# A change to a kernel

A Trainium2 kernel in raw Bass. Each change is traced through the code before it is run; then its result is given, and at the end why.

## The inputs

The reference program's inputs, by name, type and shape:

~~~text
x: float32 [32, 56, 128]
ctx_1024: float32 [32, 1500, 128]
L0_attn_Wq: float32 [128, 128]
L0_attn_Wkv: float32 [64, 128]
L0_attn_Wproj: float32 [128, 128]
L0_xattn_Wqkv: float32 [384, 128]
L0_xattn_Wout: float32 [128, 128]
L0_xattn_b_out: float32 [128]
L0_xattn_Wgate: float32 [128, 128]
L0_xattn_b_gate: float32 [128]
L0_xattn_gamma: float32 [128]
L0_xattn_beta: float32 [128]
L0_ffn_w_router: float32 [128, 8]
L0_ffn_b_router: float32 [8]
L0_ffn_w1: float32 [8, 128, 512]
L0_ffn_b1: float32 [8, 512]
L0_ffn_w2: float32 [8, 512, 128]
L0_ffn_b2: float32 [8, 128]
~~~

## The kernel

This version passes the check below. Parts that the changes do not touch are left out, as marked.

~~~python
from contextlib import ExitStack
import numpy as np
import concourse.bass as bass
from concourse import mybir
F32 = mybir.dt.float32
F32R = mybir.dt.float32r
U32 = mybir.dt.uint32
BF16 = mybir.dt.bfloat16
I32 = mybir.dt.int32
ALU = mybir.AluOpType
ACT = mybir.ActivationFunctionType
AX = mybir.AxisListType
B, T, D = 32, 56, 128
S = 1500
NH, HD = 16, 8
NKV = 4
N = B * T
TP = 2 * T
NT = N // TP
CH = 125
NC = S // CH
KB = 500
NB = S // KB
HQ = NH * T
NP = B // 2
HALF = HQ // 2
GH = 4
NG = NH // GH
GC = GH * T
VH = 2
NMX = HQ // 128
E, F, TOPK = 8, 512, 2
CAP = max(1, int(1.25 * N / E))
SLOTS = E * CAP
NQ = SLOTS // TP
FAR = 2 * SLOTS
PART = 64
NOWHERE = 4 * N
WHOLE = 1.5 * 2 ** 23
FT = F // 128
EPS_LN = 1e-5
EPS_NORM = 1e-6
VW = HD + 1
VROW = NH * VW + 14
NGRP = 4
BARRED = 1024
VAR_STEPS = 4
RSTD_STEPS = 5
BIAS_LEN = 128
HAT = 13
QC = 3
CQ = NC // QC
BQ = NC // 4
W_COLS = [("qk", D + NKV * HD), ("v", NKV * HD), ("proj", D), ("xq", D), ("xqp", D), ("xk", D),
          ("xv", D), ("out", D), ("gate", D), ("gamma", 1), ("beta", 1), ("b_out", D), ("b_gate", D),
          ("router", E), ("b_router", E)]
C_COLS = [("ident", 128), ("causal", T), ("mask8", NH // 2), ("mask16", NH), ("mask4", GH), ("cosq", T), ("sinq", T),
          ("cosa", HD), ("sina", HD), ("before", TP), ("ones", TP), ("iota", E), ("slot", E),
          ("edge", NQ + 1), ("within", TP), ("high", TOPK * NT), ("low", TOPK * NT)]
def columns(cols):
    at, out = 0, {}
    for name, n in cols:
        out[name] = (at, at + n)
        at += n
    return out, at
W_AT, W_N = columns(W_COLS)
C_AT, C_N = columns(C_COLS)
def strided(ap, dims, off=0):
    return bass.AP(ap.tensor, ap.offset + off, [list(ap.ap[0])] + [list(d) for d in dims])
def positive(eng, sem, value):
    if not isinstance(value, int) or value > 0:
        eng.wait_ge(sem, value)
class Own:
    def __init__(self, eng, sem):
        self.eng, self.sem, self.n = eng, sem, 0
    def mark(self, ins):
        ins.then_inc(self.sem, 1)
        self.n += 1
    def settle(self):
        self.eng.wait_ge(self.sem, self.n)
    def link(self, ins):
        self.mark(ins)
        self.settle()
class Core:
    def __init__(self, nc, ctx):
        self.nc, self.ctx = nc, ctx
    def sb(self, name, shape, dt=F32):
        return self.ctx.enter_context(self.nc.sbuf_tensor(name, shape, dt))
    def sem(self, name):
        return self.ctx.enter_context(self.nc.semaphore(name))
# ... lines 91 to 109 left out
PIECE = NC // NB
CTX_GOT = 16 * NB
CONTEXT_ARRAYS = ("stats", "apart", "square", "mean", "scaled", "rstd", "shift")
CONTEXT_SIGNALS = ("stats_made", "var_made", "rstd_made", "xn_made")
# ... lines 114 to 139 left out
def normalise_chunk(act, at, n, half, c):
    if c == 0:
        act.wait_ge(at["rstd_made"], RSTD_STEPS * (n + 1))
    x = at["xin"][0:CH, half, c, :]
    act.activation(x, x, ACT.Identity, bias=at["shift"][:, c:c + 1], scale=at["rstd"][:, c:c + 1])\
       .then_inc(at["xn_made"], 1)
def self_attention(nc, psum, wt, ct, x1, xq_split, start, tables, ins):
    x_rows, x_cols, wpack, cpack, ctx_in, rope, hats, nodes = ins
    hat_dram, node_dram = tables
    W = lambda n: wt[:, W_AT[n][0]:W_AT[n][1]]
    C = lambda n: ct[:, C_AT[n][0]:C_AT[n][1]]
    ident = C("ident")
    NQK = D + NKV * HD
    NHK = NH + NKV
    GT = NT // NGRP
    GN = GT * TP
    LANE = NKV * VW
    with ExitStack() as ctx:
# ... lines 158 to 214 left out
        BANKS = ((6, 7), (0, 1), (2, 3), (4, 5))
# ... lines 216 to 219 left out
        def _(sp):
            wide = W_AT["v"][1]
            sp.dma_start(wt[:, 0:wide], wpack[:, 0:wide]).then_inc(got_wq, 16)
            sp.dma_start(ct[:], cpack).then_inc(got_c, 16)
            sp.dma_start(node32[:], nodes).then_inc(table_got, 16)
            sp.dma_start(hat32[:], hats).then_inc(table_got, 16)
            sp.dma_start(wt[:, wide:], wpack[:, wide:]).then_inc(got_w, 16)
            sp.dma_start(xr[:], x_rows.rearrange("(t p) d -> p t d", p=TP)).then_inc(got_r, 16)
            for n in range(2):
                for r in range(NB):
                    piece = slice(PIECE * r, PIECE * (r + 1))
                    sp.dma_start(start["xin"][:, n, piece, :], ctx_in[n, :, piece]).then_inc(start["ctx_got"][n], 16)
            sp.dma_start(start["tab"][:], rope).then_inc(start["tab_got"], 16)
            sp.wait_ge(table_made, 2)
            sp.dma_start(hat_dram, hatr[:].bitcast(F32)).then_inc(table_put, 16)
            sp.dma_start(node_dram, noder[:].bitcast(F32)).then_inc(table_put, 16)
            for g in range(NGRP):
                sp.wait_ge(q_split, g + 1)
                few = slice(2 * GT * g, 2 * GT * (g + 1))
                for c in range(NG):
                    rows = slice(32 * c, 32 * c + 32)
                    for part, src in ((0, q_hi[rows, group(g)]), (1, q_lo[rows, g % 2, :])):
                        sp.dma_start(xq_split[part, few, :, c, :].rearrange("b r t -> r b t"),
                                     src.bitcast(F32).rearrange("r (b t) -> r b t", t=T)).then_inc(q_stored[g % 2], 16)
            for s in q_stored:
                sp.wait_ge(s, 16 * NG * NGRP)
            sp.wait_ge(table_put, 32)
# ... lines 247 to 270 left out
            def scores(n):
                pe.wait_ge(spread, n + 1)
                if n % GT == 0:
                    pe.wait_ge(kT_out, n // GT + 1)
                if n < 2:
                    pe.wait_ge(sq_out, n + 2)
                    pe.wait_ge(v_out, 2 * (n + 2))
                if n == 0:
                    pe.wait_ge(rounded, 1)
                    pe.wait_ge(padded, 1)
                if n >= 2:
                    pe.wait_ge(e_made, n - 1)
                i = n % GT
                for h in range(2):
                    for r in range(2):
                        at = (2 * i + r) * T
                        pe.matmul(psum[64 * r:64 * r + 64, 2 * (n % 2) + h, 0:HALF],
                                  kT[64 * h:64 * h + 64, (n // GT) % 2, at:at + 64],
                                  qbd[64 * h:64 * h + 64, n % 2, r, :, :], start=True, stop=False,
                                  skip_group_check=True)
                for h in range(2):
                    for r in range(2):
                        mm = pe.matmul(psum[64 * r:64 * r + 64, 2 * (n % 2) + h, 0:HALF],
                                       cr[64 * h:64 * h + T, 64 * h:64 * h + 64],
                                       strided(cr[64 * h:64 * h + T, 128:128 + T], [[0, NH // 2], [1, T]]),
                                       start=False, stop=True, skip_group_check=True)
                mm.then_inc(s_made, 1)
# ... lines 298 to 320 left out
            def turn_y(g):
                pe.wait_ge(y_made, 2 * (g + 1))
                for i in range(GT):
                    mm = pe.transpose(psum[:, 6, i * TP:(i + 1) * TP], y[:, g % 2, i, :], ident[0:TP, 0:TP])
                mm.then_inc(yT_made, 1)
            def output(g):
                pe.wait_ge(yT_out, g + 1)
                for i in range(GT):
                    mm = pe.matmul(psum[0:TP, 6, i * D:(i + 1) * D], yT[:, i * TP:(i + 1) * TP], W("proj"),
                                   start=True, stop=True)
                mm.then_inc(pr_made, 1)
            def turn_xn(g):
                pe.wait_ge(xn_made, GT * (g + 1))
                for i in range(GT):
                    mm = pe.transpose(psum[:, 7, i * TP:(i + 1) * TP], xn[:, i, :], ident[0:TP, 0:TP])
                mm.then_inc(xnT_made, 1)
            def queries(g, part):
                pe.wait_ge(xnT_out, g + 1)
                name, bank = (("xq", 7), ("xqp", 6))[part]
                pe.matmul(psum[:, bank, 0:GN], W(name), xnT[:], start=True, stop=True).then_inc(q_made, 1)
# ... lines 341 to 409 left out
            def queries_out(g):
                act.wait_ge(d_made, 2 * g + 1)
                if g >= 2:
                    act.wait_ge(spread, GT * (g - 1))
                act.copy(qT[:, g % 2, :], psum[:, 6, 0:GN]).then_inc(qT_out, 1)
            def exponential(n):
                act.wait_ge(s_made, n + 1)
                if n >= 3:
                    act.wait_ge(o_made, n - 2)
                act.activation(prob[:, n % 3, :].rearrange("p (a c) -> p a c", a=2),
                               psum[:, 2 * (n % 2):2 * (n % 2) + 2, 0:HALF], ACT.Exp,
                               scale=HD ** -0.5).then_inc(e_made, 1)
# ... lines 422 to 428 left out
            def yT_copy(g):
                act.wait_ge(yT_made, g + 1)
                if g:
                    act.wait_ge(pr_made, g)
                act.copy(yT[:], psum[:, 6, 0:GN]).then_inc(yT_out, 1)
# ... lines 434 to 448 left out
            def high_part(g):
                act.wait_ge(q_summed, g + 1)
                act.copy(q_hi[:, group(g)], q_sum[:, g % 2, :]).then_inc(q_rounded, 1)
            def lengths(first, beyond):
                act.wait_ge(nrm_in, beyond)
                act.activation(nrm[:, 1, first:beyond, :], nrm[:, 0, first:beyond, :], ACT.Sqrt).then_inc(nrm_out, 1)
# ... lines 455 to 496 left out
            def turned_part(g):
                dve.wait_ge(qk_out, g + 1)
                if g >= 2:
                    dve.wait_ge(d_made, 2 * (g - 1))
                own.mark(dve.tensor_tensor(heads(t1, g % 2), heads(qk, g),
                                           strided(C("cosa")[0:TP], [[0, GT * NHK], [1, HD]]), ALU.mult))
            def squares(g):
                dve.wait_ge(sq_out, g + 1)
                dve.tensor_reduce(nrm[:, 0, g, :], heads(sq, g), AX.X, ALU.add).then_inc(nrm_in, 1)
            def both_parts(g):
                dve.wait_ge(sin_made, 2 * (g + 1))
                own.settle()
                own.mark(dve.tensor_tensor(flat(t1, g % 2), flat(t1, g % 2), flat(t2, g % 2), ALU.add))
            def inverse(first, beyond):
                dve.wait_ge(nrm_out, 1 if first == 0 else 2)
                own.link(dve.tensor_scalar(nrm[:, 2, first:beyond, :], nrm[:, 1, first:beyond, :], EPS_NORM, None,
                                           ALU.add))
                own.link(dve.reciprocal(nrm[:, 0, first:beyond, :], nrm[:, 2, first:beyond, :]))
            def unit(g):
                own.settle()
                dve.tensor_tensor(heads(t1, g % 2), heads(t1, g % 2), strided(nrm[:, 0, g, :], [[1, GT * NHK], [0, HD]]),
                                  ALU.mult).then_inc(qn_made, 1)
            def keys_out(g):
                dve.wait_ge(d_made, 2 * g + 2)
                if g >= 2:
                    dve.wait_ge(s_made, GT * (g - 1))
                dve.tensor_copy(kT[:, g % 2, 0:GN], psum[:, 7, 0:GN]).then_inc(kT_out, 1)
# ... lines 524 to 567 left out
            def low_part(g):
                dve.wait_ge(q_rounded, g + 1)
                if g >= 2:
                    dve.wait_ge(q_stored[g % 2], 32 * NG)
                dve.tensor_tensor(q_lo[:, g % 2, :], q_sum[:, g % 2, :], q_hi[:, group(g)].bitcast(F32), ALU.subtract)\
                   .then_inc(q_split, 1)
# ... lines 574 to 590 left out
            turned_part(3)
            both_parts(3)
            unit(3)
            normalise(0)
            keys_out(2)
            first_norm(0)
            normalise(1)
            keys_out(3)
            first_norm(1)
            rotate_queries(0)
            low_part(0)
            dve.wait_ge(start["ctx_got"][0], CTX_GOT)
            for c in range(NC):
                dve.bn_stats(start["stats"][:, c, :], start["xin"][0:CH, 0, c, :]).then_inc(start["stats_made"], 1)
            variance(dve, start, 0)
            normalise(2)
            first_norm(2)
            rotate_queries(1)
            low_part(1)
            normalise(3)
            first_norm(3)
            rotate_queries(2)
            low_part(2)
            rotate_queries(3)
            low_part(3)
        @block.gpsimd
        def _(pool):
            pool.memset(start["vx"][:], 1.0)
            for m, value in enumerate((1.0 / D, -0.5)):
                pool.memset(start["whole"][:, m, :], value).then_inc(whole_made, 1)
            for m, value in enumerate((EPS_LN, -0.5)):
                pool.memset(known[:, m, :], value).then_inc(known_made, 1)
            pool.wait_ge(got_c, 16)
            own = Own(pool, own_p)
            def deviations(g):
                var, r, s2 = mv[:, :, 1], dev[:, g % 2, :], second[:, g % 2, :]
                a, b = work[:, 0, :], work[:, 1, :]
                if g == 0:
                    pool.wait_ge(known_made, 2)
                if g >= 2:
                    pool.wait_ge(xn_made, GT * (g - 1))
                pool.wait_ge(var_made, GT * (g + 1))
                own.link(pool.tensor_tensor(a, var, known[:, 0, :], ALU.add))
                pool.tensor_tensor(r, a, known[:, 1, :], ALU.pow).then_inc(dev_made, 1)
                pool.wait_ge(dev_made, g + 1)
                own.link(pool.tensor_tensor(a, var, r, ALU.mult))
                own.link(pool.tensor_tensor(b, a, r, ALU.mult))
                own.link(pool.tensor_tensor(a, b, known[:, 0, :], ALU.add))
                pool.tensor_tensor(s2, a, known[:, 1, :], ALU.pow).then_inc(second_made, 1)
            def swapped(g):
                pool.wait_ge(qk_out, g + 1)
                for a in range(2):
                    lo, hi = 4 * a, 4 - 4 * a
                    pool.tensor_tensor(heads(t2, g % 2)[:, :, lo:lo + 4], heads(qk, g)[:, :, hi:hi + 4],
                                       strided(C("sina")[0:TP], [[0, GT * NHK], [1, 4]], lo), ALU.mult)\
                        .then_inc(sin_made, 1)
            swapped(0)
            swapped(1)
            for n in range(NP):
                g, i = divmod(n, GT)
                if i == 0:
                    pool.wait_ge(qT_out, g + 1)
                if n >= 2:
                    pool.wait_ge(s_made, n - 1)
                at = 2 * i * T
                pool.tensor_tensor(qbd[:, n % 2, :, :, :],
                                   strided(qT[:, g % 2, at:at + TP], [[T, 2], [0, NH // 2], [1, T]]),
                                   strided(C("mask8"), [[0, 2], [1, NH // 2], [0, T]]), ALU.mult).then_inc(spread, 1)
                if n in (1, 3):
                    if n == 3:
                        pool.wait_ge(qn_made, 2)
                    else:
                        pool.wait_ge(qn_made, 1)
                    swapped(2 + n // 2)
                if n in (9, 13):
                    deviations((n - 9) // 4)
            deviations(2)
            deviations(3)
            pool.wait_ge(whole_made, 2)
            inverse_deviation(pool, start, 0)
def cross_attention(nc, psum, wt, ct, xq_split, tables, o_dram, start, ctx_in):
    hat_dram, node_dram = tables
    C = lambda n: ct[:, C_AT[n][0]:C_AT[n][1]]
    ident = C("ident")
    NVG = NH // VH
    OC = VH * T
    with ExitStack() as ctx:
        k = Core(nc, ctx)
        xin, tab, vx, qh, ctx_got, tab_got = (start[n] for n in ("xin", "tab", "vx", "qh", "ctx_got", "tab_got"))
        stats = start["stats"]
        stats_made, rstd_made, xn_made = (start[n] for n in ("stats_made", "rstd_made", "xn_made"))
        W = lambda n: wt[:, W_AT[n][0]:W_AT[n][1]]
        xT = k.sb("b_xT", [128, 2, S])
        kt = k.sb("b_kt", [128, NB, 2, KB])
        khi = k.sb("b_khi", [128, 2, S], F32R)
        klo = k.sb("b_klo", [128, 2, S], F32R)
        stack = k.sb("b_stack", [128, 2, NG, S], F32R)
        qs = k.sb("b_qs", [96, 2, NG, T])
        qstack = k.sb("b_qstack", [97 + 2 * HAT, 2, QC, NG, GC], F32R)
        qmax = k.sb("b_qmax", [128, 2, NH, T], F32R)
        prob = k.sb("b_prob", [CH, 4, HQ])
        mx = k.sb("b_mx", [128, NMX, NB])
        mx1 = k.sb("b_mx1", [128, NMX])
        mneg = k.sb("b_mneg", [NMX, 128], F32R)
        o_sb = k.sb("b_o", [128, 2 * VH, 2, T])
        q_got = [k.sem("b_q_even"), k.sem("b_q_odd")]
        stack_got = [k.sem("b_stack_even"), k.sem("b_stack_odd")]
        m_got = [k.sem("b_m_even"), k.sem("b_m_odd")]
        o_put = k.sem("b_o_put")
        bias_got = [[k.sem(f"b_bias_{b}_{j}") for j in range(QC)] for b in ("even", "odd")]
        hat_put = k.sem("b_hat_put")
        xT_made, xT_out, k_made, k_rot, k_crossed, k_turned, k_sum, k_hi, k_split = (
            k.sem("b_xT_made"), k.sem("b_xT_out"), k.sem("b_k_made"), k.sem("b_k_rot"), k.sem("b_k_crossed"),
            k.sem("b_k_turned"), k.sem("b_k_sum"), k.sem("b_k_hi"), k.sem("b_k_split"))
        v_made, v_out = k.sem("b_v_made"), k.sem("b_v_out")
        qm_made, qk_made = k.sem("b_qm_made"), k.sem("b_qk_made")
        g_made, g_red, g_max, gT_made, m_made = (k.sem("b_g_made"), k.sem("b_g_red"), k.sem("b_g_max"),
                                                 k.sem("b_gT_made"), k.sem("b_m_made"))
        s_made, e_made, pv_made, o_out = k.sem("b_s_made"), k.sem("b_e_made"), k.sem("b_pv_made"), k.sem("b_o_out")
        block = ctx.enter_context(nc.Block())
        BV, BX, BK = 4, 5, 6
        NU = NB * NMX
        UNIT_AT = 5
        UNITS = (1, 2, 2, 2) * NB
        assert sum(UNITS) == NU
        VALUES_AT = (3, 5, 7)
        FIRST, LAST = 2, 27
        def periods(eng, period):
            for p in range(-4, FIRST):
                period(0, p)
            with eng.Fori(FIRST // 2, (LAST + 1) // 2) as i:
                period(i, 0)
                period(i, 1)
            for p in range(LAST + 1, B):
                period(0, p)
        def live(i, n):
            return not isinstance(i, int) or 0 <= n < B
        def later(i, n):
            return live(i, n) and (not isinstance(i, int) or n > 0)
        def seq(i, n):
            return 2 * i + n
        def pair(i, n):
            return i + n // 2
        def units(p, c):
            n, at = (p + 2, c - UNIT_AT) if c >= UNIT_AT else (p + 1, c + NC - UNIT_AT)
            return n, range(sum(UNITS[:at]), sum(UNITS[:at + 1]))
        @block.sync
        def _(sp):
            def bias(n, c):
                row = 32 * (c // BQ)
                sp.dma_start(qstack[97:97 + 2 * HAT, n % 2, c % QC, :, :].rearrange("p g c -> p (g c)").bitcast(F32),
                             node_dram[row:row + 2 * HAT, (c % BQ) * HQ:(c % BQ + 1) * HQ])\
                  .then_inc(bias_got[n % 2][c % QC], 16)
            def first_rows():
                for b in range(2):
                    for g in range(NG):
                        sp.dma_start(stack[96:97 + 2 * HAT, b, g, :].bitcast(F32), hat_dram).then_inc(hat_put, 16)
                for n in range(2):
                    for c in range(QC):
                        bias(n, c)
            def next_context(i, n, r):
                positive(sp, xT_made, NB * (seq(i, n) - 2) + r + 1)
                piece = slice(PIECE * r, PIECE * (r + 1))
                sp.dma_start(xin[:, n % 2, piece, :], ctx_in[seq(i, n), :, piece]).then_inc(ctx_got[n % 2], 16)
            def next_queries(i, n):
                positive(sp, qk_made, QC * (seq(i, n) - 1))
                for row, part in ((0, 0), (1, 1), (2, 0)):
                    sp.dma_start(qs[32 * row:32 * row + 32, n % 2, :, :], xq_split[part, seq(i, n)])\
                      .then_inc(q_got[n % 2], 16)
            def stack_keys(i, n, g):
                if g == 0:
                    sp.wait_ge(k_split, NB * (seq(i, n) + 1))
                    positive(sp, s_made, NC * (seq(i, n) - 1))
                for row, part in ((0, khi), (1, khi), (2, klo)):
                    sp.dma_start(stack[32 * row:32 * row + 32, n % 2, g, :].bitcast(F32),
                                 part[32 * g:32 * g + 32, n % 2, :].bitcast(F32)).then_inc(stack_got[n % 2], 16)
            def negated_maxima(i, n):
                sp.wait_ge(m_made, seq(i, n) + 1)
                for j in range(QC):
                    sp.dma_start(qstack[96:97, n % 2, j, :, :].rearrange("p g c -> p (g c)").bitcast(F32),
                                 mneg[:].bitcast(F32)).then_inc(m_got[n % 2], 16)
            def sums(i, n):
                sp.wait_ge(o_out, seq(i, n) + 1)
                sp.dma_start(o_dram[pair(i, n)], o_sb[:]).then_inc(o_put, 16)
            def period(i, p):
                if isinstance(i, int) and p == -1:
                    first_rows()
                if live(i, p + 4) and (not isinstance(i, int) or p + 4 >= 2):
                    for r in range(NB):
                        next_context(i, p + 4, r)
                for c in range(NC):
                    if live(i, p) and (c + QC < NC or live(i, p + 2)):
                        sp.wait_ge(s_made, NC * seq(i, p) + c + 1)
                        bias(p, (c + QC) % NC)
                    if c in (2, 4, 6, 8) and live(i, p + 1):
                        stack_keys(i, p + 1, c // 2 - 1)
                    if c == 8 and live(i, p + 1):
                        negated_maxima(i, p + 1)
                    if c == 7 and live(i, p + 2):
                        next_queries(i, p + 2)
                    if c == 3 and (p - 1) % 2 and live(i, p - 1):
                        sums(i, p - 1)
            periods(sp, period)
            sums(0, B - 1)
            sp.wait_ge(o_put, 16 * B // 2)
        @block.tensor
        def _(pe):
            def values(i, n, c):
                positive(pe, e_made, NC * seq(i, n) + c + 1)
                if c == 0:
                    pe.wait_ge(v_out, NB * (seq(i, n) + 1))
                    positive(pe, o_out, seq(i, n))
                for half in range(NVG // 4):
                    for j in range(4):
                        g = 2 * j + half
                        mm = pe.matmul(psum[32 * j:32 * j + 32, BV, half * OC:(half + 1) * OC],
                                       vx[:, n % 2, c, VH * VW * g:VH * VW * g + 32],
                                       prob[:, c % 4, OC * g:OC * (g + 1)],
                                       start=(c == 0 and half == 0), stop=(c == NC - 1), skip_group_check=True)
                mm.then_inc(pv_made, 1)
            def scores(i, n, c):
                if c == 0 and n == 0 and isinstance(i, int):
                    pe.wait_ge(hat_put, 16 * 2 * NG)
                if c == 0:
                    pe.wait_ge(stack_got[n % 2], 16 * 3 * NG * (pair(i, n) + 1))
                    pe.wait_ge(qk_made, QC * (seq(i, n) + 1))
                    pe.wait_ge(m_got[n % 2], 16 * QC * (pair(i, n) + 1))
                pe.wait_ge(bias_got[n % 2][c % QC], 16 * (CQ * pair(i, n) + c // QC + 1))
                positive(pe, e_made, NC * seq(i, n) + c - 1)
                for g in range(NG):
                    mm = pe.matmul(psum[0:CH, 2 * (c % 2) + g // 2, GC * (g % 2):GC * (g % 2 + 1)],
                                   stack[0:97 + 2 * HAT, n % 2, g, c * CH:(c + 1) * CH],
                                   qstack[:, n % 2, c % QC, g, :], start=True, stop=True)
                mm.then_inc(s_made, 1)
            def turn(i, n, r):
                pe.wait_ge(xn_made, NC * seq(i, n) + PIECE * (r + 1))
                if r == 0:
                    positive(pe, k_crossed, NB * seq(i, n))
                else:
                    pe.wait_ge(xT_out, NB * seq(i, n) + r)
                for c in range(PIECE):
                    mm = pe.transpose(psum[:, BX, c * CH:(c + 1) * CH], xin[0:CH, n % 2, PIECE * r + c, :],
                                      ident[0:CH, 0:CH])
                mm.then_inc(xT_made, 1)
            def keys(i, n, r):
                if r == 0:
                    pe.wait_ge(xT_out, NB * (seq(i, n) + 1))
                if r == 1:
                    positive(pe, v_out, NB * (seq(i, n) - 1) + 1)
                if r == 2:
                    positive(pe, v_out, NB * seq(i, n))
                if r:
                    pe.wait_ge(k_crossed, NB * seq(i, n) + r)
                pe.matmul(psum[:, BX, 0:KB], W("xk"), xT[:, n % 2, r * KB:(r + 1) * KB],
                          start=True, stop=True).then_inc(k_made, 1)
            def vals(i, n, r):
                if r == 2:
                    pe.wait_ge(m_made, seq(i, n) + 1)
                elif not isinstance(i, int) or n + 1 < B:
                    pe.wait_ge(k_crossed, NB * (seq(i, n) + 1) + r + 1)
                elif r == 1:
                    pe.wait_ge(v_out, NB * seq(i, n) + 1)
                for c in range(PIECE):
                    at = (PIECE * r + c) * CH
                    mm = pe.matmul(psum[0:CH, BX, c * D:(c + 1) * D], xT[:, n % 2, at:at + CH], W("xv"),
                                   start=True, stop=True)
                mm.then_inc(v_made, 1)
            def maxima(i, n, j):
                r, m = divmod(j, NMX)
                if m == 0:
                    pe.wait_ge(k_hi, NB * seq(i, n) + r + 1)
                if j == 0:
                    pe.wait_ge(qm_made, seq(i, n) + 1)
                positive(pe, g_red, NU * seq(i, n) + j - 1)
                pe.matmul(psum[:, BK + (seq(0, n) * NU + j) % 2, 0:KB],
                          qmax[:, n % 2, :, :].rearrange("p h q -> p (h q)")[:, 128 * m:128 * (m + 1)],
                          khi[:, n % 2, r * KB:(r + 1) * KB], start=True, stop=True).then_inc(g_made, 1)
            def period(i, p):
                for c in range(NC):
                    if live(i, p):
                        scores(i, p, c)
                    n, js = units(p, c)
                    for j in js:
                        if live(i, n):
                            maxima(i, n, j)
                    if c in (0, 4, 8) and live(i, p + 2):
                        keys(i, p + 2, c // 4)
                    if c in VALUES_AT and live(i, p + 1):
                        vals(i, p + 1, VALUES_AT.index(c))
                    if c >= 9 and live(i, p + 3):
                        turn(i, p + 3, c - 9)
                    if c == 6 and live(i, p + 1):
                        pe.wait_ge(g_max, seq(i, p + 1) + 1)
                        pe.wait_ge(v_out, NB * seq(i, p + 1) + 2)
                        pe.transpose(psum[0:NMX, BX, 0:128], mx1[:], ident).then_inc(gT_made, 1)
                    for d in (2, 1):
                        if c == 0 and live(i, p - 1):
                            values(i, p - 1, NC - d)
                        if c and c % 2 == 0 and live(i, p):
                            values(i, p, c - d)
            periods(pe, period)
            values(0, B - 1, NC - 2)
            values(0, B - 1, NC - 1)
        @block.scalar
        def _(act):
            def out(i, n):
                act.wait_ge(pv_made, NC * (seq(i, n) + 1))
                if n % 2 == 0:
                    positive(act, o_put, 16 * pair(i, n))
                act.copy(o_sb[:, :, n % 2, :], psum[:, BV, 0:2 * OC].rearrange("p (c t) -> p c t", t=T))\
                   .then_inc(o_out, 1)
            def round_keys(i, n, r):
                act.wait_ge(k_sum, NB * seq(i, n) + r + 1)
                if r == 0:
                    positive(act, stack_got[n % 2], 16 * 3 * NG * pair(i, n))
                    positive(act, g_made, NU * (seq(i, n) - 1))
                act.copy(khi[:, n % 2, r * KB:(r + 1) * KB], kt[:, r, 0, :]).then_inc(k_hi, 1)
            NORM_AT = (2, 2, 4, 4, 4, 5, 6, 6, 8, 8, 9, 10)
            def period(i, p):
                for c in range(NC):
                    if live(i, p):
                        act.wait_ge(s_made, NC * seq(i, p) + c + 1)
                        positive(act, pv_made, NC * seq(i, p) + c - 3)
                        act.activation(prob[:, c % 4, :].rearrange("p (a c) -> p a c", a=2),
                                       psum[0:CH, 2 * (c % 2):2 * (c % 2) + 2, 0:HALF], ACT.Exp).then_inc(e_made, 1)
                    if c == 1 and live(i, p - 1):
                        out(i, p - 1)
                    if c in VALUES_AT and live(i, p + 1):
                        r, n = VALUES_AT.index(c), p + 1
                        act.wait_ge(v_made, NB * seq(i, n) + r + 1)
                        if r == 0:
                            positive(act, pv_made, NC * (seq(i, n) - 1))
                        act.copy(vx[:, n % 2, PIECE * r:PIECE * (r + 1), 0:NH * VW]
                                 .rearrange("p c (h d) -> p c h d", h=NH)[:, :, :, 0:HD],
                                 psum[0:CH, BX, 0:512].rearrange("p (c h d) -> p c h d", c=PIECE, h=NH))\
                           .then_inc(v_out, 1)
                    if c >= 9 and live(i, p + 3):
                        r, n = c - 9, p + 3
                        act.wait_ge(xT_made, NB * seq(i, n) + r + 1)
                        if r == 0:
                            positive(act, v_made, NB * (seq(i, n) - 1))
                            positive(act, k_made, NB * (seq(i, n) - 1))
                        act.activation(xT[:, n % 2, r * KB:(r + 1) * KB], psum[:, BX, 0:KB], ACT.Identity,
                                       bias=W("beta"), scale=W("gamma")).then_inc(xT_out, 1)
                    for t in range(NC):
                        if NORM_AT[t] == c and later(i, p + 3):
                            normalise_chunk(act, start, seq(i, p + 3), (p + 3) % 2, t)
                    if c in (3, 7, 11) and live(i, p + 2):
                        round_keys(i, p + 2, c // 4)
            periods(act, period)
            out(0, B - 1)
        @block.vector
        def _(dve):
            partner = [f // HD * HD + (f % HD + HD // 2) % HD for f in range(32)]
            def reduce(i, n, j):
                r, m = divmod(j, NMX)
                dve.wait_ge(g_made, NU * seq(i, n) + j + 1)
                if j == 0:
                    positive(dve, g_max, seq(i, n))
                dve.tensor_reduce(mx[:, m, r:r + 1], psum[:, BK + (seq(0, n) * NU + j) % 2, 0:KB], AX.X, ALU.max)\
                   .then_inc(g_red, 1)
            def rotate(i, n, r):
                t, rope = kt[:, r, :, :], tab[:, :, r * KB:(r + 1) * KB]
                dve.wait_ge(k_made, NB * seq(i, n) + r + 1)
                positive(dve, k_split, NB * (seq(i, n) - 1) + r + 1)
                dve.tensor_tensor(t[:, 0, :], psum[:, BX, 0:KB], rope[:, 0, :], ALU.mult).then_inc(k_rot, 1)
                dve.stream_shuffle(mask=partner, out=t[:, 1, :], in_=psum[:, BX, 0:KB]).then_inc(k_crossed, 1)
            def statistics(i, n, first):
                if first == 0:
                    dve.wait_ge(ctx_got[n % 2], CTX_GOT * (pair(i, n) + 1))
                    positive(dve, rstd_made, RSTD_STEPS * seq(i, n))
                for c in (first, first + 1):
                    dve.bn_stats(stats[:, c, :], xin[0:CH, n % 2, c, :]).then_inc(stats_made, 1)
            def negate(i, n):
                dve.wait_ge(gT_made, seq(i, n) + 1)
                positive(dve, m_got[(n - 1) % 2], 16 * QC * (pair(i, n - 1) + 1))
                dve.tensor_scalar(mneg[:], psum[0:NMX, BX, 0:128], -1.0, None, ALU.mult)\
                   .then_inc(m_made, 1)
            STATS_AT = (3, 3, 5, 6, 7, 9)
            def period(i, p):
                for c in range(NC):
                    n, js = units(p, c)
                    for j in js:
                        if live(i, n):
                            reduce(i, n, j)
                    if c in (0, 4, 8) and live(i, p + 2):
                        rotate(i, p + 2, c // 4)
                    if c == 4 and live(i, p + 1):
                        dve.wait_ge(g_red, NU * (seq(i, p + 1) + 1))
                        dve.tensor_reduce(mx1[:], mx[:], AX.X, ALU.max).then_inc(g_max, 1)
                    if c == 6 and live(i, p + 1):
                        negate(i, p + 1)
                    for t in range(NC // 2):
                        if STATS_AT[t] == c and later(i, p + 4):
                            statistics(i, p + 4, 2 * t)
                    if c == 9 and later(i, p + 4):
                        variance(dve, start, seq(i, p + 4))
            dve.wait_ge(tab_got, 16)
            periods(dve, period)
        @block.gpsimd
        def _(pool):
            mask4 = C("mask4")
            def spread_max(i, n):
                positive(pool, g_made, NU * (seq(i, n) - 1))
                at = seq(i, n) * T
                pool.tensor_tensor(qmax[:, n % 2, :, :], strided(qh[:, bass.ds(at, T)].bitcast(F32), [[0, NH], [1, T]]),
                                   strided(C("mask16"), [[1, NH], [0, T]]), ALU.mult).then_inc(qm_made, 1)
            def spread(i, n, j):
                if j == 0:
                    positive(pool, s_made, NC * (seq(i, n) - 1))
                    pool.wait_ge(q_got[n % 2], 48 * (pair(i, n) + 1))
                pool.tensor_tensor(qstack[0:96, n % 2, j, :, :].rearrange("p g (h q) -> p g h q", h=GH),
                                   strided(qs[:, n % 2, :, :], [[T, NG], [0, GH], [1, T]]),
                                   strided(mask4[0:96], [[0, NG], [1, GH], [0, T]]), ALU.mult).then_inc(qk_made, 1)
            def add_turned(i, n, r):
                t = kt[:, r, :, :]
                pool.wait_ge(k_crossed, NB * seq(i, n) + r + 1)
                pool.tensor_tensor(t[:, 1, :], t[:, 1, :], tab[:, 1, r * KB:(r + 1) * KB], ALU.mult)\
                    .then_inc(k_turned, 1)
                pool.wait_ge(k_turned, NB * seq(i, n) + r + 1)
                pool.tensor_tensor(t[:, 0, :], t[:, 0, :], t[:, 1, :], ALU.add).then_inc(k_sum, 1)
            def low_keys(i, n, r):
                cols = slice(r * KB, (r + 1) * KB)
                pool.wait_ge(k_hi, NB * seq(i, n) + r + 1)
                pool.tensor_tensor(klo[:, n % 2, cols], kt[:, r, 0, :], khi[:, n % 2, cols].bitcast(F32),
                                   ALU.subtract).then_inc(k_split, 1)
            def period(i, p):
                if live(i, p + 1):
                    low_keys(i, p + 1, 2)
                if later(i, p + 3):
                    inverse_deviation(pool, start, seq(i, p + 3))
                if live(i, p + 2):
                    add_turned(i, p + 2, 0)
                if live(i, p + 1):
                    spread(i, p + 1, 0)
                    spread(i, p + 1, 1)
                if live(i, p + 2):
                    add_turned(i, p + 2, 1)
                    low_keys(i, p + 2, 0)
                if live(i, p + 1):
                    spread(i, p + 1, 2)
                if live(i, p + 2):
                    add_turned(i, p + 2, 2)
                    low_keys(i, p + 2, 1)
                if live(i, p + 3):
                    spread_max(i, p + 3)
            periods(pool, period)
def mix_and_experts(nc, psum, wt, ct, x1, o_dram, tokens, made, ins, out):
    w1, b1, w2, b2 = ins
    token_rows = tokens.rearrange("(n t p) d -> p n t d", n=TOPK, p=TP)
    made_rows = made.rearrange("(n t p) d -> p n t d", n=TOPK, p=TP)
    W = lambda n: wt[:, W_AT[n][0]:W_AT[n][1]]
    C = lambda n: ct[:, C_AT[n][0]:C_AT[n][1]]
    ident = C("ident")
    OC = VH * T
    SEG = N // 4
    with ExitStack() as ctx:
        k = Core(nc, ctx)
        o = k.sb("c_o", [128, NT, 2 * VH, TP])
        att = k.sb("c_att", [TP, NT, D])
        gated = k.sb("c_gated", [TP, NT, D])
        x2 = k.sb("c_x2", [TP, NT, D])
        cT = k.sb("c_cT", [128, N])
        x2T = cT
        rden = k.sb("c_rden", [TP, 2, 2 * NH])
        mv = k.sb("c_mv", [TP, NT, 2])
        stats = k.sb("c_stats", [TP, NT, 6])
        rstd = k.sb("c_rstd", [TP, 2, NT])
        rt = k.sb("c_rt", [TP, 8, NT, E])
        col = k.sb("c_col", [TP, 2, NT])
        top = k.sb("c_top", [TP, NT, 8])
        topi = k.sb("c_topi", [TP, NT, 8], U32)
        topf = k.sb("c_topf", [TP, NT, 8])
        rowf = k.sb("c_rowf", [TP, TOPK, NT])
        block_of = k.sb("c_block_of", [TP, TOPK * NT])
        within = k.sb("c_within", [TP, TOPK * NT])
        parts = k.sb("c_parts", [TP, TOPK * NT, 2 * NQ], BF16)
        hot = k.sb("c_hot", [TP, TOPK * NT, TP], BF16)
        found = k.sb("c_found", [TP, 6, NQ])
        back = k.sb("c_back", [TP, NQ], U32)
        wk = k.sb("c_wk", [TP, TOPK, NT])
        w1s = k.sb("c_w1", [128, E, F])
        w2s = k.sb("c_w2", [128, E, FT, D])
        b1s = k.sb("c_b1", [128, E, FT])
        b2s = k.sb("c_b2", [128, E])
        hid = k.sb("c_hid", [128, 2, FT, CAP])
        xb = k.sb("c_xb", [TP, NQ, D])
        xbT = k.sb("c_xbT", [128, SLOTS])
        obT = k.sb("c_obT", [128, SLOTS])
        picked = o[0:TP].rearrange("p b c t -> p (b c t)")[:, 0:TOPK * NT * D]\
                        .rearrange("p (n t d) -> p n t d", n=TOPK, t=NT)
        y = att
        rest = TOPK * NT * D
        reached = o[0:TP].rearrange("p b c t -> p (b c t)")[:, rest:rest + TOPK * NT * (NQ + 1)]\
                         .rearrange("p (q j) -> p q j", j=NQ + 1)
        rest += TOPK * NT * (NQ + 1)
        run = o[0:TP].rearrange("p b c t -> p (b c t)")[:, rest + TOPK * NT * NQ:rest + TOPK * NT * NQ + 2 * (8 + NT) * E]\
                     .rearrange("p (n t e) -> p n t e", n=2, e=E)
        inside = o[0:TP].rearrange("p b c t -> p (b c t)")[:, rest:rest + TOPK * NT * NQ]\
                        .rearrange("p (q j) -> p q j", j=NQ)
        got_o, got_f = [k.sem(f"c_got_o_{n}") for n in range(4)], k.sem("c_got_f")
        own_v = k.sem("c_own_v")
        oT_made, att_out, aT_made, aT_out, w_made, a_out, cT_made, cT_out, g_made, g_out, sig_out = (
            k.sem("c_oT_made"), k.sem("c_att_out"), k.sem("c_aT_made"), k.sem("c_aT_out"), k.sem("c_w_made"),
            k.sem("c_a_out"), k.sem("c_cT_made"), k.sem("c_cT_out"), k.sem("c_g_made"), k.sem("c_g_out"),
            k.sem("c_sig_out"))
        std_in, std_out, x2_made, x2T_made, x2T_out, l_made = (
            k.sem("c_std_in"), k.sem("c_std_out"), k.sem("c_x2_made"), k.sem("c_x2T_made"), k.sem("c_x2T_out"),
            k.sem("c_l_made"))
        e_in, e_out, sel_made, p_made, hot_made = (
            k.sem("c_e_in"), k.sem("c_e_out"), k.sem("c_sel"), k.sem("c_p_made"), k.sem("c_hot"))
        cleared, zeroed, kept = k.sem("c_cleared"), k.sem("c_zeroed"), k.sem("c_kept")
        queued = [k.sem(f"c_queued_{n}") for n in range(NQ // 4)]
        bT_made, bT_out, h_made, h_out, z_made, z_out = (k.sem("c_bT_made"), k.sem("c_bT_out"), k.sem("c_h_made"),
                                                         k.sem("c_h_out"), k.sem("c_z_made"), k.sem("c_z_out"))
        zT_made, zT_out = k.sem("c_zT_made"), k.sem("c_zT_out")
        less_made = k.sem("c_less_made")
        placed, found_made, index_made, shifted = (k.sem("c_placed"), k.sem("c_found_made"), k.sem("c_index_made"),
                                                   k.sem("c_shifted"))
        got = [k.sem(f"c_got_{n}") for n in range(4)]
        fin, stored = k.sem("c_fin"), k.sem("c_stored")
        weights_made, second_weighted = k.sem("c_weights_made"), k.sem("c_second_weighted")
        block = ctx.enter_context(nc.Block())
        @block.sync
        def _(sp):
            for n in range(4):
                sp.dma_start(o[:, 4 * n:4 * n + 4].rearrange("p b c t -> p b (c t)"),
                             o_dram[4 * n:4 * n + 4].rearrange("b p c s t -> p b (c s t)")).then_inc(got_o[n], 16)
            sp.wait_ge(cleared, 1)
            for n in range(TOPK):
                sp.dma_start(made_rows[:, n], xb[:, 0:NT, :]).then_inc(zeroed, 16)
            sp.dma_start(w1s[:], w1).then_inc(got_f, 16)
            sp.dma_start(w2s[:], w2).then_inc(got_f, 16)
            sp.dma_start(b1s[:], b1).then_inc(got_f, 16)
            sp.dma_start(b2s[:], b2).then_inc(got_f, 16)
            sp.wait_ge(x2_made, NT)
            for n in range(4):
                for c in range(TOPK):
                    sp.dma_start(token_rows[:, c, 4 * n:4 * n + 4, :], x2[:, 4 * n:4 * n + 4, :]).then_inc(kept, 16)
            sp.wait_ge(placed, 16 * NQ)
            for n in range(4):
                for c in range(TOPK):
                    sp.dma_start(picked[:, c, 4 * n:4 * n + 4, :], made_rows[:, c, 4 * n:4 * n + 4, :])\
                      .then_inc(got[n], 16)
            out_rows = out.rearrange("(t p) d -> p t d", p=TP)
            for n in range(4):
                sp.wait_ge(fin, 4 * n + 4)
                sp.dma_start(out_rows[:, 4 * n:4 * n + 4, :], gated[:, 4 * n:4 * n + 4, :]).then_inc(stored, 16)
            sp.wait_ge(zeroed, 16 * TOPK)
            sp.wait_ge(stored, 64)
        @block.gpsimd
        def _(pool):
            pool.wait_ge(cT_made, 4)
            pool.tensor_tensor(gated[:], gated[:], x1[:], ALU.subtract).then_inc(less_made, 1)
            last = slice(NT - 4, NT)
            pool.wait_ge(less_made, 1)
            pool.tensor_tensor(x1[:, last, :], x1[:, last, :], x1[:, last, :], ALU.add).then_inc(less_made, 1)
            pool.wait_ge(less_made, 2)
            pool.wait_ge(sig_out, 1)
            pool.tensor_tensor(gated[:, last, :], gated[:, last, :], x2[:, last, :], ALU.mult).then_inc(less_made, 1)
            pool.wait_ge(less_made, 3)
            pool.tensor_tensor(gated[:, last, :], gated[:, last, :], x1[:, last, :], ALU.add).then_inc(less_made, 1)
            pool.wait_ge(index_made, 1)
            pool.tensor_tensor(parts[:, :, 0:NQ], inside, strided(C("high")[0:TP], [[1, TOPK * NT], [0, NQ]]),
                               ALU.mult).then_inc(less_made, 1)
            pool.wait_ge(index_made, 2)
            pool.wait_ge(kept, 16 * 4 * TOPK)
            pool.wait_ge(zeroed, 16 * TOPK)
            for j in range(NQ):
                pool.indirect_dma_start(
                    out=xb[:, j, :], out_offset=None, in_=tokens,
                    in_offset=bass.IndirectOffsetOnAxis(ap=back[:, j:j + 1], axis=0), bounds_check=TOPK * N - 1,
                    oob_is_err=False).then_inc(queued[j // 4], 16)
            for n in range(NQ // 2):
                pool.wait_ge(zT_out, n + 1)
                for j in range(2 * n, 2 * n + 2):
                    pool.indirect_dma_start(
                        out=made, out_offset=bass.IndirectOffsetOnAxis(ap=back[:, j:j + 1], axis=0),
                        in_=xb[:, j, :], in_offset=None, bounds_check=TOPK * N - 1, oob_is_err=False)\
                        .then_inc(placed, 16)
            for n in range(1, 4):
                part = picked[:, 1, 4 * n:4 * n + 4, :]
                pool.wait_ge(second_weighted, 4 * (n + 1))
                pool.tensor_tensor(part, part, x2[:, 4 * n:4 * n + 4, :], ALU.add).then_inc(less_made, 1)
        GROUPS = [-(-(e + 1) * CAP // (4 * TP)) for e in range(E)]
        def turn(pe, made, waited, src, rows, bank):
            for t in range(NT):
                pe.wait_ge(waited, t + 1)
                mm = pe.transpose(psum[:, bank + t // 4, (t % 4) * TP:(t % 4 + 1) * TP], src[:, t, :],
                                  ident[0:rows, 0:rows])
                if t % 4 == 3:
                    mm.then_inc(made, 1)
# ... lines 1183 to 1233 left out
            def turn_in(n):
                pe.wait_ge(queued[n], 64)
                positive(pe, bT_out, n)
                for i in range(4):
                    mm = pe.transpose(psum[:, 5, i * TP:(i + 1) * TP], xb[:, 4 * n + i, :], ident[0:TP, 0:TP])
                mm.then_inc(bT_made, 1)
# ... lines 1240 to 1282 left out
        def _(act):
            def evacuate(made, out_sem, dst):
                for n in range(4):
                    act.wait_ge(made, n + 1)
                    act.copy(dst[:, n * SEG:(n + 1) * SEG], psum[:, 4 + n, 0:SEG]).then_inc(out_sem, 1)
            evacuate(aT_made, aT_out, cT)
            act.wait_ge(w_made, 4)
            evacuate(cT_made, cT_out, cT)
            act.wait_ge(g_out, 4)
            act.activation(x2[:], x2[:], ACT.Sigmoid).then_inc(sig_out, 1)
            act.wait_ge(std_in, 1)
            act.activation(rstd[:, 0, :], rstd[:, 0, :], ACT.Sqrt).then_inc(std_out, 1)
            evacuate(x2T_made, x2T_out, x2T)
            act.wait_ge(e_in, 1)
            act.activation(rt[:, 1, :, :], rt[:, 0, :, :], ACT.Exp).then_inc(e_out, 1)
            act.wait_ge(got_f, 64)
            brought = 0
            for e in range(E):
                while brought < GROUPS[e]:
                    act.wait_ge(bT_made, brought + 1)
                    act.copy(xbT[:, brought * SEG:(brought + 1) * SEG], psum[:, 5, 0:SEG]).then_inc(bT_out, 1)
                    brought += 1
                for f in range(FT):
                    act.wait_ge(h_made, FT * e + f + 1)
                    if e >= 2:
                        act.wait_ge(z_made, e - 1)
                    act.activation(hid[:, e % 2, f, :], psum[:, f, 0:CAP], ACT.Gelu, bias=b1s[:, e, f:f + 1])\
                       .then_inc(h_out, 1)
            def finish(n):
                act.wait_ge(shifted, n + 1)
                for t in range(4 * n, 4 * n + 4):
                    act.activation(gated[:, t, :], y[:, t, :], ACT.Identity, bias=col[:, 0, t:t + 1],
                                   scale=rstd[:, 1, t:t + 1]).then_inc(fin, 1)
            def weighted(n):
                act.wait_ge(got[n], 16 * TOPK)
                for t in range(4 * n, 4 * n + 4):
                    act.activation(picked[:, 1, t, :], picked[:, 1, t, :], ACT.Copy, scale=wk[:, 1, t:t + 1])\
                       .then_inc(second_weighted, 1)
            act.wait_ge(weights_made, 1)
            weighted(0)
            for n in range(4):
                if n < 3:
                    weighted(n + 1)
                act.wait_ge(std_in, 2 + n)
                act.activation(rstd[:, 0, 4 * n:4 * n + 4], rstd[:, 0, 4 * n:4 * n + 4], ACT.Sqrt).then_inc(std_out, 1)
                if n >= 1:
                    finish(n - 1)
            finish(3)
        @block.vector
        def _(dve):
# ... lines 1333 to 1400 left out
            Q = TOPK * NT
# ... lines 1402 to 1434 left out
            def expert_out(e):
                dve.wait_ge(z_made, e + 1)
                dve.tensor_scalar(obT[:, e * CAP:(e + 1) * CAP], psum[:, 4, 0:CAP], b2s[:, e:e + 1], None,
                                  ALU.add).then_inc(z_out, 1)
            def rows_out(n):
                dve.wait_ge(zT_made, n + 1)
                dve.wait_ge(bT_made, (2 * n + 1) // 4 + 1)
                dve.tensor_copy(xb[:, 2 * n:2 * n + 2, :],
                                psum[0:TP, 6 + n % 2, 0:2 * D].rearrange("p (t d) -> p t d", t=2)).then_inc(zT_out, 1)
# ... lines 1444 to 1453 left out
            def finish(n):
                q = slice(4 * n, 4 * n + 4)
                dve.wait_ge(std_out, 2 + n)
                own.link(dve.reciprocal(rstd[:, 1, q], rstd[:, 0, q]))
                dve.scalar_tensor_tensor(out=col[:, 0, q], in0=mv[:, q, 0], scalar=-1.0, in1=rstd[:, 1, q],
                                         op0=ALU.mult, op1=ALU.mult).then_inc(shifted, 1)
# ... lines 1460 to 1483 left out
def decoder_layer(nc, x_rows, x_cols, ctx_in, wpack, cpack, rope, hats, nodes, w1, b1, w2, b2, out):
    xq_split = nc.dram_tensor("xq_split", [2, B, 32, NG, T], F32, kind="Internal").ap()
    node_dram = nc.dram_tensor("bias_nodes", [128, BQ * HQ], F32, kind="Internal").ap()
    o_dram = nc.dram_tensor("o_sums", [NT, 128, 2 * VH, 2, T], F32, kind="Internal").ap()
    tokens = nc.dram_tensor("tokens", [TOPK * N, D], F32, kind="Internal").ap()
    made = nc.dram_tensor("made", [TOPK * N, D], F32, kind="Internal").ap()
    with ExitStack() as ctx:
        k = Core(nc, ctx)
        psum = ctx.enter_context(nc.psum_tensor("psum", [128, 8, 512], F32))
# ... lines 1493 to 1503 left out
        hat_dram = nc.dram_tensor("bias_hats", [1 + 2 * HAT, S], F32, kind="Internal").ap()
# ... lines 1505 to 1508 left out
def resize_weights(n_in, n_out):
    step = n_in / n_out
    at = (np.arange(n_out) + 0.5) * step - 0.5
    w = np.maximum(0.0, 1.0 - np.abs(at[None, :] - np.arange(n_in)[:, None]) / max(step, 1.0))
    return w / w.sum(0, keepdims=True)
def rotary(positions, width):
    half = width // 2
    inv = (np.float32(1.0) / np.float32(10000.0) ** (np.arange(0, width, 2, dtype=np.float32) / np.float32(width)))
    ang = (np.arange(positions, dtype=np.float32)[:, None] * inv[None, :].astype(np.float32)).astype(np.float32)
    cos, sin = np.cos(ang.astype(np.float64)), np.sin(ang.astype(np.float64))
    return np.concatenate([cos, cos], 1), np.concatenate([-sin, sin], 1), half
def half_precision_pair(a):
    a = a.astype(np.float32)
    bits = a.view(np.uint32).astype(np.uint64)
    hi = ((bits + 0x800) & 0xFFFFF000).astype(np.uint32).view(np.float32)
    return hi, (a - hi).astype(np.float32)
def constants():
    c = np.zeros((128, C_N), np.float32)
    def put(name, a):
        lo, _ = C_AT[name]
        c[:a.shape[0], lo:lo + a.shape[1]] = a
# ... lines 1530 to 1545 left out
    put("iota", np.tile(np.arange(E), (128, 1)))
    put("slot", np.tile(np.arange(E) * CAP, (128, 1)))
# ... lines 1548 to 1550 left out
    put("edge", np.tile(TP * np.arange(NQ + 1), (128, 1)))
    put("within", np.tile(np.arange(TP), (128, 1)))
# ... lines 1553 to 1573 left out
def kernel(x, ctx_1024, L0_attn_Wq, L0_attn_Wkv, L0_attn_Wproj, L0_xattn_Wqkv, L0_xattn_Wout, L0_xattn_b_out,
# ... lines 1575 to 1602 left out
    args = [nc.dram_tensor(n, v.shape, F32, kind="ExternalInput").ap() for n, v in arrays.items()]
    out = nc.dram_tensor("out", (N, D), F32, kind="ExternalOutput").ap()
# ... lines 1605 to 1608 left out
~~~

## The check

Each version is built for the chip and then run in the instruction-level simulator with its race detector on. The run must end, and the outputs must be finite and agree with the reference within bounds. A version can fail by a data race, a semaphore race, a deadlock, NaN or inf, wrong values, a read of memory that it has not written, or a refusal by the build. The simulator fills memory that was never written with NaN and refuses most reads of bytes that still belong to an earlier tile.

## Change 1, to the kernel above

~~~diff
--- before.py
+++ after.py
@@ -788,7 +788,7 @@
                         negated_maxima(i, p + 1)
                     if c == 7 and live(i, p + 2):
                         next_queries(i, p + 2)
-                    if c == 3 and (p - 1) % 2 and live(i, p - 1):
+                    if c == 4 and (p - 1) % 2 and live(i, p - 1):
                         sums(i, p - 1)
             periods(sp, period)
             sums(0, B - 1)
@@ -867,6 +867,11 @@
                           khi[:, n % 2, r * KB:(r + 1) * KB], start=True, stop=True).then_inc(g_made, 1)
             def period(i, p):
                 for c in range(NC):
+                    for d in (3, 2):
+                        if c == 1 and live(i, p - 1):
+                            values(i, p - 1, NC + 1 - d)
+                        if c > 1 and c % 2 and live(i, p):
+                            values(i, p, c - d)
                     if live(i, p):
                         scores(i, p, c)
                     n, js = units(p, c)
@@ -883,11 +888,6 @@
                         pe.wait_ge(g_max, seq(i, p + 1) + 1)
                         pe.wait_ge(v_out, NB * seq(i, p + 1) + 2)
                         pe.transpose(psum[0:NMX, BX, 0:128], mx1[:], ident).then_inc(gT_made, 1)
-                    for d in (2, 1):
-                        if c == 0 and live(i, p - 1):
-                            values(i, p - 1, NC - d)
-                        if c and c % 2 == 0 and live(i, p):
-                            values(i, p, c - d)
             periods(pe, period)
             values(0, B - 1, NC - 2)
             values(0, B - 1, NC - 1)
@@ -913,7 +913,7 @@
                         positive(act, pv_made, NC * seq(i, p) + c - 3)
                         act.activation(prob[:, c % 4, :].rearrange("p (a c) -> p a c", a=2),
                                        psum[0:CH, 2 * (c % 2):2 * (c % 2) + 2, 0:HALF], ACT.Exp).then_inc(e_made, 1)
-                    if c == 1 and live(i, p - 1):
+                    if c == 2 and live(i, p - 1):
                         out(i, p - 1)
                     if c in VALUES_AT and live(i, p + 1):
                         r, n = VALUES_AT.index(c), p + 1
~~~

### Trace

1. Hunks, in order.
   - Sync `period`: `sums(i, p - 1)` moves from c == 3 to c == 4 (`o_sb`, `o_dram`, `o_out`, `o_put`).
   - PE `period`, added: `values` now precedes `scores`, at c == 1 for p-1 and at odd c > 1 for p (bank 4, `prob`, `vx`, `e_made`, `pv_made`).
   - PE `period`, removed: the `values` calls at even c, after the other PE work.
   - Scalar `period`: `out(i, p - 1)` moves from c == 1 to c == 2.

2. Is each chunk still consumed once and in order? At c == 1, `NC + 1 - d` gives 10, 11 for p-1. At c = 3, `c - d` gives 0, 1; at 5, chunks 2, 3; at 11, chunks 8, 9. Period p=0 skips sequence -1 because `live` is false. In the loop, `period(1, 0)` calls `values(1, -1, 10)`: seq 1, parity -1 % 2 = 1. Period 28 takes chunks 10, 11 of 27. Period 31 ends at chunk 9, and the unchanged tail `values(0, B - 1, NC - 2)` and `NC - 1` supply 10 and 11. All 12 are covered, so each absolute `pv_made` target keeps its meaning.

3. Can `prob` be overwritten early, or starve? Exp c writes slot c % 4 after `pv_made, NC * seq(i, p) + c - 3`, meaning chunk c-4 is done. Exp 4 needs chunk 0, issued at PE c=3; exp 5 needs chunk 1, also c=3; exp 10 needs chunk 6, at c=9. Exps 0 and 1 of the next period need chunks 8 and 9, issued at c=11. Exp 2 needs chunk 10, issued at c=1. Every producer precedes the `scores(c)` that the exp itself awaits. The reads wait `e_made` c+1 for their own chunk. Safe and fed.

4. Does `values` ahead of `scores` create a cycle with ScalarE? At c=5, chunk 3 needs `e_made` 12*seq+4, that is exp 3. `scores(5)` needs `12*seq + 5 - 1`, the same count. At c=11, chunk 9 and `scores(11)` both need exp 9. At c=1, chunk 11 of p-1 needs 12*seq, and `scores(1)` needs `12*seq + 0`, the same. The only additional wait ahead of `scores` is at c=3: `positive(pe, o_out, seq(i, n))`, with `v_out` for n, whose copies belong to period p-1.

5. Trace that `o_out` wait. `out(p-1)` stands in ScalarE c=2 directly after exp 2. Exp 2 needs `s_made` of chunk 2, issued at PE c=2, and `pv_made` 12*seq-1. `out` then needs `pv_made` 12*seq, completed by PE c=1. PE reaches both before stopping at c=3, and ScalarE's c=2 normalisation comes after `out`. Leaving `out` at c=1 or c=2 would both work; no cycle.

6. Bank 4: chunk 0 of p is issued at c=3 with `start=(c == 0 and half == 0)`, which clears the written bits over the bank and quadrants (the Trainium skill, PSUM page). Does `out` still read the old sums then? `out` reads after chunk 11's `pv_made`, and chunk 0 waits `o_out` = seq(p). Neither collision nor lost sums. Half 1 overwrites where half 0 cleared the bits, and later chunks accumulate in PE program order.

7. `vx` reuse: at ScalarE c=3, r=0 writes parity p+1 after `pv_made, NC * (seq(i, n) - 1)` = 12*seq(p). The last reader is chunk 11 of p-1 at PE c=1, before the `vals` at c=3 that feeds this copy. The wait is explicit; r=1, 2 follow on the same queue.

8. `o_sb`: `sums` of odd p-1 now follows SP's wait `s_made` of chunk 4. `scores(4)` follows PE c=3, which already waited the same `o_out`, so SP cannot stall there. The next even `out`, in period p+1, waits `o_put, 16 * pair`; that DMA was issued in period p at c=4 without depending on the later `out`. The odd half rides on that earlier wait. Sixteen `sums` still run: odd sequences to 29 in periods, 31 after.

9. Did anything lean on the removed position of `values` for bank 6? `keys` r=1, 2 wait `v_out`; `vals` waits `k_crossed` or `m_made`, or `v_out` at r=1 for n=31; the transpose at c=6 waits `v_out`. The bare case is `vals` r=0 for n=31 in period 30: its earlier reader is `rotate(31, 2)`. `maxima` j=14, at PE c=1, waits `k_hi` 3, which follows `k_sum` and `k_crossed`. That wait is untouched and precedes c=3.

10. Bodies `variance` and `inverse_deviation` are left out; neither is altered, and the moved waits take nothing from them. Operands, shapes and space are unchanged, so the build meets no new form.

11. No fault was found. The riskiest new access is chunk 0 restarting bank 4 at c=3, closed by `positive(pe, o_out, seq(i, n))` with `out` at c=2; next is the `vx` copy at c=3, closed by its `pv_made` wait. The forecast is a pass.

Verdict before the run: it passes the check (chance of passing: 95 in 100).

### Result

The version passed the check. It also gave the right result on a Trainium2 chip.

## Why change 1 passed

A near version deadlocked:

~~~text
DeadlockException: Deadlock detected!
simulate(): machine quiescent with 49 timeline(s) still parked — deadlock:
  core 0 I-1419: parked on SemWait { wait: SyncWait { sync_type: semaphore, id: 193, ant_name: Some("b_s_made"), wait_mode: sem_ge_imm, wait_value: Some(15), wait_reg: None }, receive_overhead_ns: 0 }
  core 0 I-2312: parked on SemWait { wait: SyncWait { sync_type: semaphore, id: 196, ant_name: Some("b_o_out"), wait_mode: sem_ge_imm, wait_value: Some(1), wait_reg: None }, receive_overhead_ns: 29 }
[cut]
~~~

From that version to this one:

~~~diff
--- before.py
+++ after.py
@@ -789,5 +789,5 @@
                     if c == 7 and live(i, p + 2):
                         next_queries(i, p + 2)
-                    if c == 5 and (p - 1) % 2 and live(i, p - 1):
+                    if c == 4 and (p - 1) % 2 and live(i, p - 1):
                         sums(i, p - 1)
             periods(sp, period)
@@ -869,7 +869,7 @@
                 for c in range(NC):
                     for d in (3, 2):
-                        if c in (0, 2) and c < d and live(i, p - 1):
-                            values(i, p - 1, NC + c - d)
-                        if c % 2 == 0 and c >= d and live(i, p):
+                        if c == 1 and live(i, p - 1):
+                            values(i, p - 1, NC + 1 - d)
+                        if c > 1 and c % 2 and live(i, p):
                             values(i, p, c - d)
                     if live(i, p):
@@ -890,6 +890,6 @@
                         pe.transpose(psum[0:NMX, BX, 0:128], mx1[:], ident).then_inc(gT_made, 1)
             periods(pe, period)
-            for d in (3, 2, 1):
-                values(0, B - 1, NC - d)
+            values(0, B - 1, NC - 2)
+            values(0, B - 1, NC - 1)
         @block.scalar
         def _(act):
@@ -914,5 +914,5 @@
                         act.activation(prob[:, c % 4, :].rearrange("p (a c) -> p a c", a=2),
                                        psum[0:CH, 2 * (c % 2):2 * (c % 2) + 2, 0:HALF], ACT.Exp).then_inc(e_made, 1)
-                    if c == 3 and live(i, p - 1):
+                    if c == 2 and live(i, p - 1):
                         out(i, p - 1)
                     if c in VALUES_AT and live(i, p + 1):
~~~

The tightest place is the restart of bank 4. At PE c == 3, `values(i, p, 0)` runs ahead of `scores(3)` and waits `positive(pe, o_out, seq(i, n))`. ScalarE issues `out(i, p - 1)` at c == 2, after exp 2. Exp 2 needs only `scores(2)`, already issued, and `pv_made` 12*seq-1. `out` itself needs 12*seq, reached by PE c == 1. So `o_out` arrives and PE goes on.

The near version put chunk 0 at PE c == 2 (`c % 2 == 0 and c >= d`, d = 2), ahead of `scores(2)`, with `out` at c == 3. For seq 1 that wait is `b_o_out` 1, as I-2312 shows. `scores(2)` of seq 1 would raise `b_s_made` to 12+3 = 15, the value I-1419 waits for. ScalarE cannot pass exp 2 to reach `out` without it. The printed part does not say which engine holds I-1419: exp 2 and SP's `bias` wait both use 15, so it may be either.

The deciding rule comes from the code's in-order queues and is confirmed by the message: `out` must stand in a ScalarE step whose scores PE issues before its `o_out` wait. Moving chunk 0 alone would not have been enough: with chunk 0 at c == 3 and `out` still at c == 3, exp 3 would wait on `scores(3)` behind the same wait (not run).

The trace in hindsight. The forecast was right. Step 5 decided it: it traced `out` after exp 2, fed by `scores(2)`, with chunk 11 done at PE c=1, against the `o_out` wait at c=3 that step 4 had singled out. One detail is false: step 9 speaks of bank 6, but `keys`, `vals` and the transpose at c=6 write `BX`, which is bank 5 (`BV, BX, BK = 4, 5, 6`); the waits it lists for that bank are right, so the forecast does not change. Recounted: 12*seq-1 for exp 2, 12*seq for `out`, 12*seq+4 on both sides at c=5, j=14 at PE c=1, and sixteen `sums`. Step 10 set aside the left-out bodies of `variance` and `inverse_deviation`; the simulator pass covers them for the checker. The chip run gave the right result, but it cannot by itself exclude a rare collision on bank 4; the `o_out` wait and the `pv_made` wait of `out` do that.

To carry over. When PE's consuming matmuls are moved ahead of `scores(c)`, check that the ScalarE evacuation they wait for stands behind only exponentials whose scores PE issues before that wait.
